# A change to a kernel

A Trainium2 kernel in raw Bass. Each change is traced through the code before it is run; then its result is given, and at the end why.

## The kernel

This version passes the check below. Parts that the changes do not touch are left out, as marked.

~~~python
from contextlib import ExitStack
import concourse.bass as bass
from concourse import mybir
ALU = mybir.AluOpType
ACT = mybir.ActivationFunctionType
F32 = mybir.dt.float32
F16 = mybir.dt.float16
I32 = mybir.dt.int32
U32 = mybir.dt.uint32
AX = mybir.AxisListType
RMAX = bass.bass_isa.ReduceOp.max
P = 128
# ... lines 13 to 15 left out
LN_SCALE = 2.0 ** 10
# ... lines 17 to 21 left out
class Steps:
    def __init__(self, eng, sem, call, per, start=0):
        self.eng, self.sem, self.per, self.n = eng, sem, per, 0
        self.base = call * per + start
    def step(self, instruction):
        instruction.then_inc(self.sem, 1)
        self.n += 1
        assert self.n <= self.per
    def wait(self):
        self.eng.wait_ge(self.sem, self.base + self.n)
    def link(self, instruction):
        self.step(instruction)
        self.wait()
def apart(eng, passed):
    eng.sem_inc(passed, 1)
# ... lines 37 to 42 left out
    def take(shape, dtype, at=None):
        n = 1
        for s in shape:
            n *= s
        words = n * (2 if dtype == F16 else 4) // 4
        a = off[0] if at is None else at
        if at is None:
            off[0] += words
        assert a + words <= arena.shape[1], (a + words, arena.shape)
        v = arena[:, a:a + words]
        if dtype != F32:
            v = v.bitcast(dtype)
        names = "abcdef"[:len(shape)]
        if len(shape) > 1:
            v = v.rearrange(f"p ({' '.join(names)}) -> p {' '.join(names)}",
                            **{names[i]: shape[i] for i in range(1, len(shape))})
        return v
    return take, off
class ExpertWeights:
    CH = 8
    SK = 6
    def __init__(self, nc, st, arena, at, w1, b1, w2):
        def sem(name):
            return st.enter_context(nc.semaphore(name))
        self.w1, self.b1, self.w2 = w1, b1, w2
        self.E, self.D, self.F = E, D, F = w1.shape
        self.KD, self.KF = D // P, F // P
        take, _ = cutter(arena[:, at:])
# ... lines 71 to 78 left out
        self.b1_loaded, self.b1_turned, self.en_made, self.init = (
            sem(s) for s in ("b1_loaded", "b1_turned", "en_made", "init3"))
# ... lines 81 to 83 left out
        self.pool_passed = sem("pool_passed_w")
    def load(self, sp, e, second):
        D, F, KF = self.D, self.F, self.KF
# ... lines 87 to 95 left out
    def reduce_max(self, pool, u):
        pool.wait_ge(self.mx_step, 5 * (u + 1))
        apart(pool, self.pool_passed)
        pool.partition_all_reduce(self.mw, self.mw, P, RMAX).then_inc(self.mx_all, 1)
    def max_part(self, dve, u, c):
        dve.wait_ge(self.raw_loaded[c], 16 * (u + 1))
        n = self.KD * self.F // 4
        s = Steps(dve, self.mx_step, u, 5)
        s.n = c
        s.step(dve.tensor_reduce(self.mw4[:, c:c + 1], self.raw[:, c * n:(c + 1) * n], AX.X, ALU.max,
                                 apply_absolute_value=True))
        if c == 3:
            s.wait()
            s.step(dve.tensor_reduce(self.mw, self.mw4, AX.X, ALU.max))
    def scales(self, dve, u, second):
        s = Steps(dve, self.s_step, u, self.SK)
        mw, wp2, hp2, hb = self.mw, self.wp2, self.hp2, self.hb
        dve.wait_ge(self.mx_all, u + 1)
        s.link(dve.tensor_scalar(mw, mw, TINY, None, ALU.max))
        s.link(dve.tensor_scalar(wp2.bitcast(I32), mw.bitcast(I32), EXPONENT, None, ALU.bitwise_and))
        if second:
            s.step(dve.tensor_scalar(self.s2.bitcast(I32), wp2.bitcast(I32), -1, float((254 + TOP) << 23),
                                     ALU.mult, ALU.add))
            s.link(dve.tensor_scalar(self.inv2, wp2, hp2[:, 0:1], 2.0 ** (-2 * TOP), ALU.mult, ALU.mult))
            s.n += 2
            dve.sem_inc(self.s_step, 2)
        else:
            s.step(dve.tensor_scalar(self.s1.bitcast(I32), wp2.bitcast(I32), -1, float((254 + TOP) << 23),
                                     ALU.mult, ALU.add))
            s.link(dve.scalar_tensor_tensor(out=hb, in0=mw, scalar=float(self.D), in1=self.mb, op0=ALU.mult,
                                            op1=ALU.add))
            s.link(dve.tensor_scalar(hp2.bitcast(I32), hb.bitcast(I32), EXPONENT, None, ALU.bitwise_and))
            dve.tensor_scalar(self.inv1, wp2, 2.0 ** -TOP / LN_SCALE, None, ALU.mult)
            s.link(dve.tensor_scalar(self.sh.bitcast(I32), hp2.bitcast(I32), -1, float((254 + TOP) << 23),
                                     ALU.mult, ALU.add))
    def split(self, second):
        return (self.w2s, self.s2) if second else (self.w1s, self.s1)
    def high_part(self, act, u, c, second):
        n = self.KD * self.F // self.CH
        w, sc = self.split(second)
        if c == 0:
            act.wait_ge(self.s_step, self.SK * u + 3)
        act.mul(w[:, 0, c * n:(c + 1) * n], self.raw[:, c * n:(c + 1) * n], sc[:, 0:1]).then_inc(self.s_hi, 1)
    def low_part(self, dve, u, c, second):
        n = self.KD * self.F // self.CH
        w, sc = self.split(second)
        dve.wait_ge(self.s_hi, self.CH * u + c + 1)
        dve.scalar_tensor_tensor(out=w[:, 1, c * n:(c + 1) * n], in0=self.raw[:, c * n:(c + 1) * n],
                                 scalar=sc[:, 0:1], in1=w[:, 0, c * n:(c + 1) * n], op0=ALU.mult,
                                 op1=ALU.subtract).then_inc(self.s_lo, 1)
class MergeOperands:
    def __init__(self, nc, st, arena, at, NB, w_qv, b_qv, g_x, g_f, w_r, b_r, hc):
        def sem(name):
            return st.enter_context(nc.semaphore(name))
        self.w_qv, self.b_qv, self.g_x, self.g_f, self.w_r, self.b_r, self.hc = w_qv, b_qv, g_x, g_f, w_r, b_r, hc
        self.D = D = w_qv.shape[1]
        self.KD = KD = D // P
        self.FT = FT = 3 * KD
        E = w_r.shape[1]
        take, off = cutter(arena)
        self.Wt = take([FT, 2, D], F16)
        late = take([2 * KD, D], F32)
        self.ft, self.x2 = [None] * 2, [None] * 2
# ... lines 159 to 166 left out
        take, _ = cutter(arena[:, at:])
        self.bqb, self.brb = take([D], F32), take([E], F32)
# ... lines 169 to 172 left out
        self.cY, self.cR, self.tx, self.tf, self.rw = (take([1], F32) for _ in range(5))
# ... lines 174 to 180 left out
        self.x_loaded = [sem("x2_loaded_0"), sem("x2_loaded_1")]
        self.y_done = sem("y_done")
# ... lines 183 to 211 left out
    def reduce_max(self, pool):
        pool.wait_ge(self.mx_router, 1)
        pool.wait_ge(self.mx_done, 4)
        pool.partition_all_reduce(self.mx, self.mx, P, RMAX).then_inc(self.mx_all, 1)
    def scales(self, dve):
        mx, t1, u, up2, sig, sc3 = self.mx, self.t1, self.u, self.up2, self.sig, self.sc3
        cinv = self.hc["ctx_inv"]
        dve.wait_ge(self.mx_all, 1)
        s = Steps(dve, self.prep, 0, 40)
        s.link(dve.scalar_tensor_tensor(out=t1[:, 0:1], in0=mx[:, 3:4], scalar=32.0, in1=mx[:, 0:1],
                                        op0=ALU.mult, op1=ALU.add))
        s.link(dve.tensor_scalar(t1[:, 0:1], t1[:, 0:1], 1 / LN_SCALE, TINY, ALU.mult, ALU.max))
        s.link(dve.scalar_tensor_tensor(out=t1[:, 1:2], in0=mx[:, 2:3], scalar=32.0, in1=mx[:, 1:2],
                                        op0=ALU.mult, op1=ALU.max))
        s.link(dve.scalar_tensor_tensor(out=u, in0=t1[:, 1:2], scalar=cinv, in1=t1[:, 0:1],
                                        op0=ALU.mult, op1=ALU.max))
        s.link(dve.tensor_scalar(up2.bitcast(I32), u.bitcast(I32), EXPONENT, None, ALU.bitwise_and))
        s.link(dve.tensor_scalar(sig.bitcast(I32), up2.bitcast(I32), -1, float((254 + TOP) << 23),
                                 ALU.mult, ALU.add))
        s.step(dve.tensor_scalar(sc3[:, 0:1], sig, 1 / LN_SCALE, None, ALU.mult))
        s.step(dve.tensor_scalar(sc3[:, 1:2], sig, cinv, None, ALU.mult))
        s.step(dve.tensor_scalar(sc3[:, 2:3], sig, cinv, 32.0, ALU.mult, ALU.mult))
        self.scaled = self.steps = s.n
# ... lines 235 to 244 left out
        s.step(dve.scalar_tensor_tensor(out=wrs[:, :, 1, :], in0=wr, scalar=rsc[:, 0:1], in1=wrs[:, :, 0, :],
                                        op0=ALU.mult, op1=ALU.subtract))
# ... lines 247 to 258 left out
        s.step(dve.scalar_tensor_tensor(out=self.W[0][:, k, :], in0=self.W[3][:, k, :],
                                        scalar=self.hcn[:, k:k + 1], in1=self.W[0][:, k, :], op0=ALU.mult,
                                        op1=ALU.add))
# ... lines 262 to 276 left out
    def merge(self, pe, q, out):
        pe.wait_ge(self.f_loaded[0], 16)
        for n, k in enumerate(self.ORDER):
            pe.wait_ge(self.w_lo, n + 1)
            for s, r in ((0, 0), (0, 1), (1, 0)):
                mm = pe.matmul(out[:, q, :], self.ft[0][:, k // self.KD, s, k % self.KD, q * P:(q + 1) * P],
                               self.Wt[:, k, r, :], start=(n + s + r == 0), stop=(n == self.FT - 1 and s == 1))
        mm.then_inc(self.y_done, 1)
# ... lines 285 to 290 left out
def attention(nc, st, ps, arena, cst, x, ctx, w_sim, b_sim, feats, rows, hc_out, mg):
    D = x.shape[1]
    KD = D // P
    NI, J = x.shape[0], ctx.shape[0]
    IB = 256
    NB = NI // IB
    QT = IB // P
    U = NI // P
    JT = -(-J // P)
    FT = mg.FT
    JR = J - (JT - 1) * P
    TC = 4
    CW = TC * P
    NC = -(-J // CW)
# ... lines 305 to 307 left out
    LAST = NC - 1
# ... lines 309 to 312 left out
    take, off = cutter(arena)
# ... lines 314 to 322 left out
    S = take([2, J + -J % 4], F32)
# ... lines 324 to 328 left out
    PT = take([LAST, 2 * TC, P], F16)
# ... lines 330 to 339 left out
    ew, ewt = take([U], F32), take([QT], F32)
# ... lines 341 to 347 left out
    stats, mv, sd, rs = take([QT, 6], F32), take([QT, 2], F32), take([QT], F32), take([QT], F32)
    gtop, ngt, f, fw = (take([1], F32) for _ in range(4))
    lneps, warm = take([1], F32), take([1], F32)
    ident, identf, onesf = cst["ident"], cst["identf"], cst["onesf"]
# ... lines 352 to 359 left out
    psY_first = ps[:, 2:4, :]
    psX, psH = ps[:, 0, 0:P], ps[:, 1, 0:KD + 1]
    def sem(name):
        return st.enter_context(nc.semaphore(name))
# ... lines 364 to 371 left out
    x_loaded, ln_step, ln_sd, ln_hi, ln_lo, e_out = (sem(s) for s in ("x_loaded", "ln_step", "ln_sd", "ln_hi", "ln_lo",
# ... lines 373 to 376 left out
    qk_done, scores_ready, max_done, m_step, exp_done, hi_done, p_ready, l_step, av_done = (
        sem(s) for s in ("qk_done", "scores_ready", "max_done", "m_step", "exp_done", "hi_done", "p_ready",
                         "l_step", "av_done"))
# ... lines 380 to 385 left out
    sp_passed, dve_passed = sem("sp_passed"), sem("dve_passed")
    mg.f_lo, mg.f_all = f_lo, 2 * U
    LK, EK = 3 * QT + 1, QT + 1
    RK, MK, GK, HK = 3, 2, 4, 7
# ... lines 390 to 396 left out
    def sync(sp):
# ... lines 398 to 449 left out
        def body(b, first=False, last=False, norms=True, loads=True, piece=None, early=False):
# ... lines 451 to 518 left out
        body(1, first=True, piece=(0, 1))
# ... lines 520 to 524 left out
        body(NB, last=True, norms=False, loads=False)
# ... lines 526 to 543 left out
    def vector(dve):
        def norm_stats(b):
# ... lines 546 to 549 left out
            s.wait()
# ... lines 551 to 561 left out
        def norm_lo(b):
            for q in range(QT):
                dve.wait_ge(ln_hi, QT * b + q + 1)
                dve.tensor_tensor(eh[:, q, 1, :], xrow(b, q), eh[:, q, 0, :], ALU.subtract).then_inc(ln_lo, 1)
        def norm_weight(b):
            s = Steps(dve, ew_step, b, EK)
            dve.wait_ge(ln_step, LK * (b + 1))
            for q in range(QT):
                if q:
                    s.wait()
# ... lines 572 to 578 left out
            s.wait()
            s.step(dve.tensor_scalar(ew[:, bass.ds(b * QT, QT)], ewt, 1 / LN_SCALE, bs[:, 0:1], ALU.mult, ALU.add))
        def query_rows(u, b, q, row, at):
            s = Steps(dve, row_step, u, RK, at)
            if not isinstance(u, int) or u:
                s.wait()
# ... lines 585 to 589 left out
        def query_lo(u, q, row):
            dve.wait_ge(row_hi, u + 1)
            dve.tensor_tensor(qh[:, q, 1, :], row, qh[:, q, 0, :], ALU.subtract).then_inc(row_step, 1)
# ... lines 593 to 626 left out
        def turned(j):
            dve.wait_ge(ct_done, j + 1)
            dve.tensor_copy(ctxT[:, :, j * P:(j + 1) * P], psT[j % 2]).then_inc(ct_out[j % 2], 1)
        def tail_low():
            low = slice(COPIES[1], COPIES[1] + JR)
            dve.wait_ge(ct_turned[LAST], 32)
# ... lines 633 to 641 left out
        def low(u, par, c):
            dve.wait_ge(hi_done, NC * u + c + 1)
# ... lines 644 to 648 left out
            else:
                dve.scalar_tensor_tensor(out=stl[:, 1, :], in0=p[:, 0:P], scalar=pscale[:, c:c + 1],
                                         in1=stl[:, 0, :], op0=ALU.mult, op1=ALU.subtract)
                dve.scalar_tensor_tensor(out=stl[:, 2, COPIES[2]:COPIES[2] + JR], in0=p[:, P:P + JR],
                                         scalar=pscale[:, c:c + 1], in1=stl[:, 2, 0:JR], op0=ALU.mult,
                                         op1=ALU.subtract).then_inc(p_ready, 1)
# ... lines 655 to 659 left out
        def pool_top(u, b, par):
            s = Steps(dve, hc_step, u, HK)
            if not isinstance(u, int) or u:
                s.wait()
# ... lines 664 to 683 left out
        def output_lows(u, q):
            for n, v in enumerate((hq, ehs)):
                dve.wait_ge(f_hi, 2 * u + n + 1)
                dve.tensor_tensor(feat[:, q, n, 1, :], v, feat[:, q, n, 0, :], ALU.subtract).then_inc(f_lo, 1)
        def half(b, i, first=False, last=False, norms=True):
            u = 2 * b + i
            par, old = i, 1 - i
# ... lines 691 to 764 left out
        s.link(dve.tensor_reduce(wmx, w23b, AX.X, ALU.max, apply_absolute_value=True))
        s.link(dve.scalar_tensor_tensor(out=bound, in0=wmx[:, 1:2], scalar=32.0, in1=wmx[:, 0:1],
                                        op0=ALU.mult, op1=ALU.add))
# ... lines 768 to 776 left out
        dve.tensor_copy(ident, identf).then_inc(eye, 1)
# ... lines 778 to 842 left out
        half(1, 0, first=True)
        half(1, 1, first=True)
# ... lines 845 to 857 left out
    def scalar(act):
# ... lines 859 to 867 left out
        def split_high(p):
# ... lines 869 to 871 left out
            act.activation(ctxN[:, 2 * p:2 * p + 2, 0, :], raw[:, 2 * p:2 * p + 2, :], ACT.Identity,
                           bias=zero[:, 0:1], scale=gscale[:, 2 * p // TC:2 * p // TC + 1]).then_inc(c_hi, 1)
        def query_high(u, q, row, ready):
# ... lines 875 to 877 left out
            act.copy(qh[:, q, 0, :], row).then_inc(row_hi, 1)
# ... lines 879 to 882 left out
        def norm_hi(b):
            if not isinstance(b, int) or b:
                act.wait_ge(e_out, 16 * b)
            for q in range(QT):
                act.wait_ge(ln_step, LK * b + 2 * QT + 2 + q)
                act.copy(eh[:, q, 0, :], xrow(b, q)).then_inc(ln_hi, 1)
        def scores(n, bank, par, c, freed=None):
# ... lines 890 to 893 left out
            act.activation(slot(par, c), psS[bank][:, 0:w], ACT.Identity, bias=zero[:, 0:1],
                           scale=sinv[:, c:c + 1]).then_inc(scores_ready, 1)
        def probabilities(u, par, c):
# ... lines 897 to 911 left out
            if c < LAST:
                act.activation(stage[:, c % 2, 0, :], p, ACT.Identity, bias=zero[:, 0:1], scale=pscale[:, c:c + 1])\
                   .then_inc(hi_done, 1)
            else:
                act.activation(stl[:, 0, :], p[:, 0:P], ACT.Identity, bias=zero[:, 0:1], scale=pscale[:, c:c + 1])
                to = stl[:, 2, 0:2 * 32].rearrange("p (r c) -> p r c", c=32)[:, :, 0:JR]
                act.activation(to, p[:, None, P:P + JR].broadcast_to([P, 2, JR]), ACT.Identity, bias=zero[:, 0:1],
                               scale=pscale[:, c:c + 1]).then_inc(hi_done, 1)
        def pool_weight(u):
            act.wait_ge(hc_step, HK * u + 3)
            act.activation(rw, tz, ACT.Exp, bias=npool[:, 0:1]).then_inc(hc_w, 1)
        def output_highs(u, q):
            for n, v in enumerate((hq, ehs)):
# ... lines 925 to 927 left out
                act.copy(feat[:, q, n, 0, :], v).then_inc(f_hi, 1)
        def half(b, i, first=False, last=False, norms=True):
            u = 2 * b + i
            par, old = i, 1 - i
# ... lines 932 to 953 left out
        def total_weight():
            act.wait_ge(hc_all, 2)
            act.activation(f, tz[:, 0:1], ACT.Exp, bias=ngt[:, 0:1]).then_inc(f_ready, 1)
        act.wait_ge(made, 4)
        act.activation(warm, zero, ACT.Sqrt, bias=lneps[:, 0:1], scale=1.0)
# ... lines 959 to 972 left out
        act.copy(qT[:, 0], psQ).then_inc(q0_ready, 1)
# ... lines 974 to 1010 left out
        half(1, 0, first=True)
        half(1, 1, first=True)
# ... lines 1013 to 1024 left out
    def tensor(pe):
# ... lines 1026 to 1059 left out
        def products(u, q, c, first=False):
# ... lines 1061 to 1064 left out
            for j in range(a, z):
# ... lines 1066 to 1068 left out
                for s, r in ((0, 0), (0, 1), (1, 0)):
                    turned = PT[:, c, s * TC + j - a, :] if c < LAST else PTl[:, s, :]
                    mm = pe.matmul(psO[q], turned, ctxN[:, j, r, :], start=(j + s + r == 0), stop=False)
            mm.then_inc(av_done, 1)
        def half(b, i, first=False, last=False):
# ... lines 1074 to 1128 left out
        half(1, 0, first=True)
        half(1, 1, first=True)
# ... lines 1131 to 1140 left out
def merge_and_route(nc, st, ps, arena, cst, x, feats, rows, x1_out, mg, ew):
    D = x.shape[1]
    KD = D // P
    NI = x.shape[0]
    IB = 256
    NB, QT = NI // IB, IB // P
    E = ew.E
    CAP = rows.shape[0] // E
# ... lines 1149 to 1166 stand in the diff
    lsum, lr = take([QT], F32), take([QT], F32)
    g2 = take([QT, 2], F32)
    m8, ix = take([QT, 8], F32), take([QT, 8], U32)
    ixf, ixc = take([2, QT], F32), take([2, QT], F32)
    oh = take([2, QT, E], F32)
    mask = take([QT, E], F16)
# ... lines 1173 to 1179 stand in the diff
    ident = cst["ident"]
    bqb, brb, wrs, cY, cR, tf = mg.bqb, mg.brb, mg.wrs, mg.cY, mg.cR, mg.tf
    psY, psY_first = [ps[:, 0:2, :], ps[:, 6:8, :]], ps[:, 2:4, :]
    psR = [ps[:, n, :].bitcast(F16).rearrange("p (c i) -> p c i", i=P) for n in (2, 5)]
# ... lines 1184 to 1186 left out
    def sem(name):
        return st.enter_context(nc.semaphore(name))
    made, start = sem("made2"), sem("start")
    f_loaded, x_loaded = mg.f_loaded, mg.x_loaded
    x_stored = [sem("x1_stored_0"), sem("x1_stored_1")]
    y_done = mg.y_done
# ... lines 1193 to 1202 stand in the diff
    RQ1, RQ = 9, 9 + 21
# ... lines 1204 to 1210 stand in the diff
            sp.wait_ge(x_stored[v], 16 * (n + 1))
            apart(sp, sp_passed)
        ew.load(sp, 0, False)
        with sp.Fori(0, NB // 2 - 1) as n:
            for v in range(2):
                sp.wait_ge(y_done, QT * (2 * n + v + 1))
                apart(sp, sp_passed)
                mg.load_feats(sp, feats, 2 * n + v + 2, v)
                store(2 * n + v, v, n)
                sp.wait_ge(y_step, YK * (2 * n + v + 1))
# ... lines 1221 to 1227 stand in the diff
    def gpsimd(pool):
        pool.wait_ge(mg.f_lo, mg.f_all)
        pool.memset(lneps, LN_EPS / LN_SCALE ** 2).then_inc(made, 1)
        pool.memset(trif, 1.0).then_inc(made, 1)
        pool.iota(tok, pattern=[[P, NI // P]], base=0, channel_multiplier=1).then_inc(made, 1)
        pool.iota(iota8, pattern=[[1, E]], base=0, channel_multiplier=0,
                  allow_small_or_imprecise_dtypes=True).then_inc(made, 1)
# ... lines 1235 to 1297 stand in the diff
            n = qs.stop - qs.start
            dve.wait_ge(logits, ready)
            s.link(dve.scalar_tensor_tensor(out=lg[:, qs], in0=psG[:, qs], scalar=cR[:, 0:1], in1=bcast(brb, n),
                                            op0=ALU.mult, op1=ALU.add))
            apart(dve, dve_passed)
            for q in range(qs.start, qs.stop):
                s.step(dve.max(m8[:, q, :], lg[:, q, :]))
            s.wait()
# ... lines 1306 to 1309 left out
            s.step(dve.tensor_tensor(lgx[:, qs, E:E + 2], m8[:, qs, 0:2], spread(m8[:, qs, 0], 2), ALU.subtract))
            s.wait()
            s.link(dve.tensor_copy(ixf[:, :, qs], ix[:, qs, 0:2].rearrange("p q k -> p k q")))
            for k in range(2):
                s.step(dve.tensor_tensor(oh[:, k, qs], bcast(iota8, n), spread(ixf[:, k, qs], E), ALU.is_equal))
# ... lines 1315 to 1323 stand in the diff
            s.link(dve.reciprocal(lr[:, qs], lsum[:, qs]))
# ... lines 1325 to 1332 stand in the diff
            dve.wait_ge(counted, passed)
            for q in range(first + 1, last + 1):
                s.link(dve.tensor_tensor(base[:, q, :], base[:, q - 1, :], psK[:, QT + q - 1, :], ALU.add))
            s.step(dve.tensor_tensor(count, base[:, last, :], psK[:, QT + last, :], ALU.add))
            s.link(dve.tensor_tensor(pos[:, qs], psK[:, qs], base[:, qs], ALU.add))
            for k in range(2):
                s.step(dve.tensor_tensor(ohp[:, k, qs], oh[:, k, qs], pos[:, qs], ALU.mult))
            s.wait()
            s.link(dve.tensor_reduce(pk[:, :, qs], ohp[:, :, qs], AX.X, ALU.add))
            s.step(dve.tensor_scalar(kp[:, :, qs], pk[:, :, qs], float(CAP), None, ALU.is_lt))
# ... lines 1343 to 1349 stand in the diff
            s.step(dve.scalar_tensor_tensor(out=info[:, :, 1:3], in0=wk[:, qs], scalar=tf[:, 0:1],
                                            in1=spread(wi[:, qs], 2), op0=ALU.mult, op1=ALU.mult))
            return s
# ... lines 1353 to 1362 stand in the diff
            assert s.n == RQ1
# ... lines 1364 to 1411 stand in the diff
        dve.wait_ge(ew.b1_loaded, 16)
# ... lines 1413 to 1524 stand in the diff
                for s, r in ((0, 0), (0, 1), (1, 0)):
                    mm = pe.matmul(psG[:, q, :], xT[:, q, s, k, :], wrs[:, k, r, :],
                                   start=(k + s + r == 0), stop=(k == KD - 1 and s == 1))
# ... lines 1528 to 1532 left out
        def counts(c):
            pe.wait_ge(r_step, RK * c + R1)
# ... lines 1535 to 1549 stand in the diff
                counts(b - 2)
            merge(b, v, 0, 6, FT, old)
# ... lines 1552 to 1558 stand in the diff
        def last_body():
            b = NB - 1
            pe.wait_ge(f_loaded[1], 16 * (NB // 2))
# ... lines 1562 to 1587 stand in the diff
    E, D, F, KD, KF, CH, SK = ew.E, ew.D, ew.F, ew.KD, ew.KF, ew.CH, ew.SK
    CAP = rows.shape[0] // E
    ST = CAP // P
    HALF = CAP // 2
    ROW = rows.shape[1]
    NT = out.shape[0]
    take, off = cutter(arena[:, :EARLY])
# ... lines 1595 to 1597 left out
    info = take([ST, 4], F32)
# ... lines 1599 to 1609 left out
    def sem(name):
        return st.enter_context(nc.semaphore(name))
# ... lines 1612 to 1616 left out
    sp_passed = sem("sp_passed_3")
    AK = 7
    def sync(sp):
# ... lines 1620 to 1622 left out
        def turn_rows(e):
            for h in range(2):
                sp.dma_start_transpose(XT.rearrange("p s k c -> p (s k) c")[:, :, h * HALF:(h + 1) * HALF],
                                       rows[bass.ds(e * CAP + h * HALF, HALF), 0:D].bitcast(F16))\
                    .then_inc(xt_loaded[h], 16)
# ... lines 1628 to 1635 stand in the diff
        sp.wait_ge(s_lo, CH)
        ew.load(sp, 0, True)
        with sp.Fori(0, E - 1) as e:
# ... lines 1639 to 1641 left out
            sp.wait_ge(s_lo, CH * (2 * e + 2))
# ... lines 1643 to 1645 left out
            sp.wait_ge(s_lo, CH * (2 * e + 3))
# ... lines 1647 to 1649 left out
    def gpsimd(pool):
        def add_rows(e, more=True):
            for t in range(ST):
                pool.wait_ge(o_scaled, ST * e + t + 1)
                apart(pool, ew.pool_passed)
                pool.indirect_dma_start(
                    out=out, out_offset=bass.IndirectOffsetOnAxis(ap=tk[1][:, t:t + 1], axis=0),
                    in_=oa[t % 2], in_offset=None, bounds_check=NT - 1, oob_is_err=False,
                    compute_op=ALU.add).then_inc(added, 16)
# ... lines 1659 to 1666 left out
    def vector(dve):
# ... lines 1668 to 1680 left out
        def layer_1(e, first=False):
            for f in range(KF):
# ... lines 1683 to 1693 left out
                dve.scalar_tensor_tensor(out=hT[:, f, 1, :], in0=h32[f % 2], scalar=sh[:, 0:1],
                                         in1=hT[:, f, 0, :], op0=ALU.mult, op1=ALU.subtract).then_inc(h_lo, 1)
        def layer_2(e, more=True):
            for t in range(ST):
# ... lines 1698 to 1703 left out
                dve.scalar_tensor_tensor(out=o32[t % 2], in0=psO[:, t % 2, :], scalar=inv2[:, 0:1], in1=b2b,
                                         op0=ALU.mult, op1=ALU.add).then_inc(o_bias, 1)
# ... lines 1706 to 1716 left out
        layer_1(0, first=True)
# ... lines 1718 to 1722 left out
    def scalar(act):
        def layer_1(e):
            for f in range(KF):
# ... lines 1726 to 1731 left out
                act.activation(h32[f % 2].rearrange("p (h i) -> p h i", h=2), psH[:, f % 2], ACT.Gelu,
                               bias=b1T[:, bass.ds(n, 1)], scale=inv1[:, 0:1]).then_inc(g_done, 1)
# ... lines 1734 to 1752 left out
    def tensor(pe):
        def layer_1(e):
            pe.wait_ge(s_lo, CH * (2 * e + 1))
# ... lines 1756 to 1768 left out
        def layer_2(e):
            pe.wait_ge(s_lo, CH * (2 * e + 2))
# ... lines 1771 to 1786 left out
def gated_layer(nc, x, ctx, g_x, g_f, w_sim, b_sim, w_qv, b_qv, w_r, b_r, w1, b1, w2, b2, out):
    x, ctx, out = (a.rearrange("o n d -> (o n) d") for a in (x, ctx, out))
    NI, D = x.shape
    E = w_r.shape[1]
    CAP = max(1, int(1.25 * NI / E))
    ROW = D + 4
    with ExitStack() as st:
        def sbuf(name, shape, dtype):
            return st.enter_context(nc.sbuf_tensor(name, shape, dtype))[:]
        arena = sbuf("arena", [P, 52400], F32)
# ... lines 1797 to 1800 left out
        ps = st.enter_context(nc.psum_tensor("ps", [P, 8, 512], F32))
        feats = nc.dram_tensor("feats", [NI, 3, 2, D], F16, kind="Internal").ap()
        rows = nc.dram_tensor("rows", [E * CAP, ROW], F32, kind="Internal").ap()
        mg = MergeOperands(nc, st, arena, SMALL, NI // 256, w_qv, b_qv, g_x, g_f, w_r, b_r, hc)
        sp_1, pool_1, dve_1, act_1, pe_1 = attention(nc, st, ps, arena[:, :SMALL], cst, x, ctx, w_sim, b_sim, feats,
                                                    rows, hc, mg)
# ... lines 1807 to 1813 stand in the diff
            sp_1(sp)
            sp_2(sp)
            sp_3(sp)
        @block.gpsimd
        def _(pool):
# ... lines 1819 to 1822 left out
        def _(dve):
# ... lines 1824 to 1827 left out
        def _(act):
# ... lines 1829 to 1832 left out
        def _(pe):
# ... lines 1834 to 1852 left out
~~~

## The check

Each version is built for the chip and then run in the instruction-level simulator with its race detector on. The run must end, and the outputs must be finite and agree with the reference within bounds. A version can fail by a data race, a semaphore race, a deadlock, NaN or inf, wrong values, a read of memory that it has not written, or a refusal by the build. The simulator fills memory that was never written with NaN and refuses most reads of bytes that still belong to an earlier tile.

## Change 1, to the kernel above

~~~diff
--- before.py
+++ after.py
@@ -1149,18 +1149,21 @@
     NS = E * CAP
     FT = mg.FT
     ROW = rows.shape[1]
-    LAST = 5
-    SPLITS = {5: (0, 1), 6: (2, 3), 7: (4, 5), 8: (6, 7)}
-    assert ew.CH == 8 and LAST == 5
+    MAXES = {4: 0, 5: 1, 6: 2, 7: 3}
+    SCALED = 8
+    SPLITS = {9: (0, 1), 10: (2, 3), 11: (4, 5), 12: (6, 7)}
+    assert ew.CH == 8
+    NR = 4
     FAR = 8192.0
     take, _ = cutter(arena[:, mg.end:EARLY])
     Wt = mg.Wt
     ft, x2 = mg.ft, mg.x2
     xn = take([QT, D], F32)
-    row = [take([QT, ROW], F32) for _ in range(3)]
+    row = [take([QT, ROW], F32) for _ in range(NR)]
     halves = [r.bitcast(F16) for r in row]
     xT = take([QT, 2, KD, P], F16)
-    stats, mv, sd, rs = take([QT, 6], F32), take([QT, 2], F32), take([QT], F32), take([QT], F32)
+    stats, mv = take([QT, 6], F32), take([QT, 2], F32)
+    sd, rs, shift = take([QT], F32), take([QT], F32), take([QT], F32)
     lneps = take([1], F32)
     iota8, tok = take([E], F32), take([NI // P], U32)
     lg, lgx, ex = take([QT, E], F32), take([QT, E + 2], F32), take([QT, E + 2], F32)
@@ -1173,7 +1176,7 @@
     count = take([E], F32)
     base, pos, ohp = take([QT, E], F32), take([QT, E], F32), take([2, QT, E], F32)
     pk, kp, tot, away = (take([2, QT], F32) for _ in range(4))
-    dsti = [take([2, QT], U32) for _ in range(3)]
+    dsti = [take([2, QT], U32) for _ in range(NR)]
     wk, wsum, wi = take([QT, 2], F32), take([QT], F32), take([QT], F32)
     tri, ones = take([P], F16), take([P], F16)
     trif = take([P], F32)
@@ -1193,10 +1196,15 @@
     y_step, sd_done, hi_done, turned, xt_ready, logits, e_done, r_step, counted = (sem(s) for s in (
         "y_step", "sd_done", "row_hi", "turned", "xt_ready", "logits", "e_done", "r_step",
         "counted"))
-    sent, row_free = [[sem(f"{name}_{v}") for v in range(2)] for name in ("sent", "row_free")]
-    sp_passed, dve_passed, pool_passed = (sem(f"{e}_passed_2") for e in ("sp", "dve", "pool"))
-    YK = 2 * QT + 2 * QT + 1 + 2 * QT
+    sent = [sem(f"sent_{r}") for r in range(NR)]
+    sp_passed, dve_passed, bias_last = sem("sp_passed_2"), sem("dve_passed_2"), sem("bias_last")
+    YQ = [QT + 1, QT + 3]
+    YN = QT + 2 * QT + QT
+    YK = YN + 2 + 2 * QT
+    YL = 7
     YB = YK * (NB - 1)
+    def earlier(b):
+        return 16 * 2 * QT * (b // NR)
     R1 = 7 + 2 * QT
     RK = R1 + 20 + QT
     RB = RK * (NB - 1)
@@ -1204,7 +1212,7 @@
     def sync(sp):
         sp.dma_start(ew.b1n, ew.b1.rearrange("e (f p) -> (e f) p", p=P)).then_inc(ew.b1_loaded, 16)
         def store(b, v, n):
-            sp.wait_ge(y_step, YK * b + 2 * QT)
+            sp.wait_ge(y_step, YK * b + YQ[1])
             apart(sp, sp_passed)
             sp.dma_start(x1_out[bass.ds(b * IB, IB), :].rearrange("(q p) d -> p q d", p=P), x2[v])\
                 .then_inc(x_stored[v], 16)
@@ -1221,7 +1229,7 @@
                 apart(sp, sp_passed)
                 mg.load_x(sp, x, 2 * n + v + 2, v)
         store(NB - 2, 0, NB // 2 - 1)
-        sp.wait_ge(y_step, YB + 9)
+        sp.wait_ge(y_step, YB + YL + 1)
         sp.dma_start(x1_out[(NB - 1) * IB:NB * IB, :].rearrange("(q p) d -> p q d", p=P), x2[1])\
             .then_inc(x_stored[1], 16)
         sp.wait_ge(x_stored[1], 16 * (NB // 2))
@@ -1235,63 +1243,57 @@
         pool.wait_ge(made, 4)
         pool.affine_select(out=trif, in_=trif, compare_op=ALU.is_gt, fill=0.0, base=0,
                            pattern=[[1, P]], channel_multiplier=-1).then_inc(made, 1)
-        pool.sem_inc(row_free[0], 1)
-        pool.sem_inc(row_free[1], 1)
         pool.iota(ew.en, pattern=[[1, E]], base=0, channel_multiplier=0,
                   allow_small_or_imprecise_dtypes=True).then_inc(ew.en_made, 1)
         pool.wait_ge(ew.init, 1)
         pool.partition_all_reduce(ew.mb, ew.mb, P, RMAX).then_inc(ew.en_made, 1)
-        def scatter(r, q, v):
+        def scatter(r, q):
             for k in range(2):
                 pool.indirect_dma_start(
                     out=rows, out_offset=bass.IndirectOffsetOnAxis(ap=dsti[r][:, k, q:q + 1], axis=0),
                     in_=row[r][:, q, :], in_offset=None, bounds_check=NS - 1, oob_is_err=False)\
-                    .then_inc(sent[v], 16)
-        def send_block(n, v):
-            pool.wait_ge(r_step, RK * (2 * n + v + 1))
-            apart(pool, pool_passed)
+                    .then_inc(sent[r], 16)
+        for b in range(NB - 1):
+            pool.wait_ge(r_step, RK * (b + 1))
+            if b >= 2:
+                pool.wait_ge(sent[(b - 2) % NR], earlier(b - 2) + 16 * 2 * QT)
             for q in range(QT):
-                scatter(v, q, v)
-        def send(n):
-            for v in range(2):
-                send_block(n, v)
-                pool.wait_ge(sent[v], 32 * QT * (n + 1))
-                pool.sem_inc(row_free[v], 1)
-        with pool.Fori(0, NB // 2 - LAST + 1) as n:
-            send(n)
-        ew.reduce_max(pool, 0)
-        with pool.Fori(NB // 2 - LAST + 1, NB // 2 - 1) as n:
-            send(n)
-        send_block(NB // 2 - 1, 0)
+                scatter(b % NR, q)
+            if b == SCALED - 3:
+                ew.reduce_max(pool, 0)
         for q in range(QT):
             pool.wait_ge(r_step, RB + RQ * (q + 1))
-            scatter(2, q, 1)
+            scatter((NB - 1) % NR, q)
     def vector(dve):
+        def add_bias(b, v, q):
+            s = Steps(dve, y_step, b, YK)
+            s.n = q
+            s.step(dve.tensor_tensor(x2[v][:, q, :], x2[v][:, q, :], bqb, ALU.add))
         def y_part(b, v, q, first=False):
             s = Steps(dve, y_step, b, YK)
-            s.n = 2 * q
-            s.link(dve.tensor_tensor(x2[v][:, q, :], x2[v][:, q, :], bqb, ALU.add))
+            s.n = YQ[q] - 1
+            s.wait()
             dve.wait_ge(y_done, QT * b + q + 1)
-            s.step(dve.scalar_tensor_tensor(out=x2[v][:, q, :], in0=(psY_first if first else psY[v])[:, q, :], scalar=cY[:, 0:1],
+            s.link(dve.scalar_tensor_tensor(out=x2[v][:, q, :], in0=(psY_first if first else psY[v])[:, q, :], scalar=cY[:, 0:1],
                                             in1=x2[v][:, q, :], op0=ALU.mult, op1=ALU.add))
-        def norm_part(b, v, n):
+            s.step(dve.bn_stats(stats[:, q, :], x2[v][:, q, :]))
+        def norm_part(b, v):
+            r = b % NR
             s = Steps(dve, y_step, b, YK)
-            s.n = 2 * QT
+            s.n = QT + 2 * QT
             s.wait()
-            for q in range(QT):
-                s.step(dve.bn_stats(stats[:, q, :], x2[v][:, q, :]))
-            s.wait()
-            apart(dve, dve_passed)
             for q in range(QT):
                 s.step(dve.bn_aggr(mv[:, q, :], stats[:, q, :]))
             dve.wait_ge(sd_done, b + 1)
             s.link(dve.reciprocal(rs, sd))
+            s.step(dve.scalar_tensor_tensor(out=shift, in0=mv[:, :, 0], scalar=-1.0, in1=rs, op0=ALU.mult, op1=ALU.mult))
             for q in range(QT):
                 s.step(dve.tensor_scalar(xn[:, q, :], x2[v][:, q, :], mv[:, q, 0:1], rs[:, q:q + 1],
                                          ALU.subtract, ALU.mult))
+            s.wait()
             for q in range(QT):
                 dve.wait_ge(hi_done, QT * b + q + 1)
-                s.step(dve.tensor_tensor(halves[v][:, q, D:2 * D], xn[:, q, :], halves[v][:, q, 0:D], ALU.subtract))
+                s.step(dve.tensor_tensor(halves[r][:, q, D:2 * D], xn[:, q, :], halves[r][:, q, 0:D], ALU.subtract))
             assert s.n == YK
         def route_1(base, qs, ready):
             s = Steps(dve, r_step, 0, RK, base)
@@ -1315,9 +1317,10 @@
             s.wait()
             s.step(dve.tensor_tensor(mask[:, qs], oh[:, 0, qs], oh[:, 1, qs], ALU.add))
             return s
-        def route_2(s, c, qs, v, exps, free, passed):
+        def route_2(s, c, qs, b, exps, passed):
             n = qs.stop - qs.start
-            info = row[v][:, qs, D:D + 4]
+            r = b % NR
+            info = row[r][:, qs, D:D + 4]
             first, last = qs.start, qs.stop - 1
             dve.wait_ge(e_done, exps)
             s.link(dve.tensor_reduce(lsum[:, qs], ex[:, qs, 0:E], AX.X, ALU.add))
@@ -1325,8 +1328,8 @@
             s.step(dve.tensor_tensor(g2[:, qs], ex[:, qs, E:E + 2], spread(lr[:, qs], 2), ALU.mult))
             s.step(dve.tensor_scalar(ixc[:, :, qs], ixf[:, :, qs], float(CAP), None, ALU.mult))
             s.step(dve.tensor_copy(base[:, first, :], count))
-            if free is not None:
-                dve.wait_ge(row_free[v], free)
+            if b >= NR:
+                dve.wait_ge(sent[r], earlier(b))
             s.step(dve.tensor_copy(info[:, :, 0:1].bitcast(U32).rearrange("p q o -> p (q o)"), tok[:, c]))
             s.step(dve.tensor_copy(info[:, :, 3], ixf[:, 0, qs]))
             s.wait()
@@ -1343,7 +1346,7 @@
             s.step(dve.tensor_scalar(away[:, :, qs], pk[:, :, qs], float(CAP), FAR, ALU.is_ge, ALU.mult))
             s.link(dve.tensor_tensor(tot[:, :, qs], pk[:, :, qs], ixc[:, :, qs], ALU.add))
             s.step(dve.tensor_tensor(wk[:, qs], kp[:, :, qs].rearrange("p k q -> p q k"), g2[:, qs], ALU.mult))
-            s.link(dve.tensor_tensor(dsti[v][:, :, qs], tot[:, :, qs], away[:, :, qs], ALU.add))
+            s.link(dve.tensor_tensor(dsti[r][:, :, qs], tot[:, :, qs], away[:, :, qs], ALU.add))
             s.link(dve.tensor_tensor(wsum[:, qs], wk[:, qs, 0], wk[:, qs, 1], ALU.add))
             s.link(dve.tensor_scalar(wsum[:, qs], wsum[:, qs], 1e-6, None, ALU.max))
             s.link(dve.reciprocal(wi[:, qs], wsum[:, qs]))
@@ -1353,10 +1356,10 @@
         def route_1_of(c):
             s = route_1(RK * c, slice(0, QT), c + 1)
             assert s.n == R1
-        def route_2_of(c, v, n):
+        def route_2_of(c):
             s = Steps(dve, r_step, c, RK)
             s.n = R1
-            s = route_2(s, bass.ds(c * QT, QT), slice(0, QT), v, c + 1, n + 1, c + 1)
+            s = route_2(s, slice(c * QT, (c + 1) * QT), slice(0, QT), c, c + 1, c + 1)
             assert s.n == RK, (s.n, RK)
         def route_1_last(q):
             s = route_1(RB + RQ * q, slice(q, q + 1), NB + q)
@@ -1364,48 +1367,51 @@
         def route_2_last(q):
             s = Steps(dve, r_step, 0, RK, RB + RQ * q)
             s.n = RQ1
-            s = route_2(s, slice((NB - 1) * QT + q, (NB - 1) * QT + q + 1), slice(q, q + 1), 2, NB + q, None, NB + q)
+            s = route_2(s, slice((NB - 1) * QT + q, (NB - 1) * QT + q + 1), slice(q, q + 1), NB - 1, NB + q, NB + q)
             assert s.n == RQ, (s.n, RQ)
-        def pre_last():
-            s = Steps(dve, y_step, NB - 1, YK + 1)
-            for q in range(QT):
-                s.step(dve.tensor_tensor(x2[1][:, q, :], x2[1][:, q, :], bqb, ALU.add))
         def rows_last(q):
-            s = Steps(dve, y_step, 0, YK + 1, YB)
-            s.n = 2 + 6 * q
-            s.wait()
+            s = Steps(dve, y_step, 0, YL * QT, YB)
+            s.n = YL * q
+            dve.wait_ge(bias_last, q + 1)
             dve.wait_ge(y_done, QT * (NB - 1) + q + 1)
             s.link(dve.scalar_tensor_tensor(out=x2[1][:, q, :], in0=psY[1][:, q, :], scalar=cY[:, 0:1],
                                             in1=x2[1][:, q, :], op0=ALU.mult, op1=ALU.add))
             s.link(dve.bn_stats(stats[:, q, :], x2[1][:, q, :]))
-            apart(dve, dve_passed)
             s.step(dve.bn_aggr(mv[:, q, :], stats[:, q, :]))
         def norm_last(q):
-            s = Steps(dve, y_step, 0, YK + 1, YB)
-            s.n = 2 + 6 * q + 3
+            s = Steps(dve, y_step, 0, YL * QT, YB)
+            s.n = YL * q + 3
             dve.wait_ge(sd_done, NB + q)
             s.link(dve.reciprocal(rs[:, q:q + 1], sd[:, q:q + 1]))
-            s.step(dve.tensor_scalar(xn[:, q, :], x2[1][:, q, :], mv[:, q, 0:1], rs[:, q:q + 1],
+            s.step(dve.scalar_tensor_tensor(out=shift[:, q:q + 1], in0=mv[:, q, 0:1], scalar=-1.0, in1=rs[:, q:q + 1],
+                                            op0=ALU.mult, op1=ALU.mult))
+            s.link(dve.tensor_scalar(xn[:, q, :], x2[1][:, q, :], mv[:, q, 0:1], rs[:, q:q + 1],
                                      ALU.subtract, ALU.mult))
-        def lows_last(q):
             dve.wait_ge(hi_done, QT * (NB - 1) + q + 1)
-            dve.tensor_tensor(halves[2][:, q, D:2 * D], xn[:, q, :], halves[2][:, q, 0:D], ALU.subtract)\
-               .then_inc(y_step, 1)
-        s = Steps(dve, start, 0, 6)
+            r = (NB - 1) % NR
+            s.step(dve.tensor_tensor(halves[r][:, q, D:2 * D], xn[:, q, :], halves[r][:, q, 0:D], ALU.subtract))
+        s = Steps(dve, start, 0, 8)
         s.step(dve.memset(ones, 1.0))
         s.step(dve.memset(count, 0.0))
-        for v in range(3):
-            s.step(dve.memset(row[v][:, :, D:D + 4], 0.0))
-        def body(b, v, n, routed=2):
+        for r in range(NR):
+            s.step(dve.memset(row[r][:, :, D:D + 4], 0.0))
+        def body(b):
+            v, n = b % 2, b // 2
             dve.wait_ge(x_loaded[v], 16 * (n + 1))
-            if routed == 2:
-                route_2_of(b - 2, v, n - 1)
-            y_part(b, v, 0, not routed)
-            if routed:
+            for q in range(QT):
+                add_bias(b, v, q)
+            if b >= 2:
+                route_2_of(b - 2)
+            y_part(b, v, 0, not b)
+            if b:
                 route_1_of(b - 1)
-            y_part(b, v, 1, not routed)
-            norm_part(b, v, n)
-        body(0, 0, 0, routed=0)
+            if b == NB - 2:
+                dve.wait_ge(x_loaded[1], 16 * (NB // 2))
+                for q in range(QT):
+                    dve.tensor_tensor(x2[1][:, q, :], x2[1][:, q, :], bqb, ALU.add).then_inc(bias_last, 1)
+            y_part(b, v, 1, not b)
+            norm_part(b, v)
+        body(0)
         dve.wait_ge(made, 5)
         s.step(dve.tensor_copy(tri, trif))
         s.wait()
@@ -1413,112 +1419,98 @@
         dve.tensor_reduce(ew.mb, ew.b1n, AX.X, ALU.max, apply_absolute_value=True).then_inc(ew.init, 1)
         dve.wait_ge(ew.b1_turned, 1)
         dve.tensor_copy(ew.b1T, psB).then_inc(ew.init, 1)
-        body(1, 1, 0, routed=1)
-        with dve.Fori(1, NB // 2 - LAST) as n:
-            body(2 * n, 0, n)
-            body(2 * n + 1, 1, n)
-        dve.wait_ge(ew.en_made, 2)
-        for n in range(NB // 2 - LAST, NB // 2):
-            for v in range(2):
-                if 2 * n + v == NB - 1:
-                    break
-                body(2 * n + v, v, n)
-                m = 2 * (n - NB // 2 + LAST) + v
-                if m < 4:
-                    ew.max_part(dve, 0, m)
-                for c in SPLITS.get(m, ()):
-                    ew.low_part(dve, 0, c, False)
-                if m == 4:
-                    ew.scales(dve, 0, False)
-        dve.wait_ge(x_loaded[1], 16 * (NB // 2))
-        pre_last()
-        route_2_of(NB - 3, 1, NB // 2 - 2)
+        for b in range(1, NB - 1):
+            body(b)
+            if b in MAXES:
+                ew.max_part(dve, 0, MAXES[b])
+            for c in SPLITS.get(b, ()):
+                ew.low_part(dve, 0, c, False)
+            if b == SCALED:
+                dve.wait_ge(ew.en_made, 2)
+                ew.scales(dve, 0, False)
+        route_2_of(NB - 3)
         rows_last(0)
         route_1_of(NB - 2)
         norm_last(0)
-        lows_last(0)
-        route_2_of(NB - 2, 0, NB // 2 - 1)
+        route_2_of(NB - 2)
         route_1_last(0)
         rows_last(1)
         norm_last(1)
-        lows_last(1)
         route_2_last(0)
         route_1_last(1)
         route_2_last(1)
     def scalar(act):
-        def body(b, v, n, routed=True):
-            if routed:
-                c = b - 1
-                for q in range(QT):
-                    act.wait_ge(turned, QT * c + q + 1)
-                    act.copy(xT[:, q].rearrange("p s k i -> p (s k) i"), psR[q]).then_inc(xt_ready, 1)
-                act.wait_ge(r_step, RK * c + 3 + 2 * QT)
-                act.activation(ex, lgx, ACT.Exp).then_inc(e_done, 1)
-            act.wait_ge(y_step, YK * b + 4 * QT)
-            act.activation(sd, mv[:, :, 1], ACT.Sqrt, bias=lneps[:, 0:1], scale=1 / LN_SCALE ** 2)\
-               .then_inc(sd_done, 1)
-            act.wait_ge(row_free[v], n + 1)
-            for q in range(QT):
-                act.wait_ge(y_step, YK * b + 4 * QT + 2 + q)
-                act.copy(halves[v][:, q, 0:D], xn[:, q, :]).then_inc(hi_done, 1)
         def copy_turned(c, q):
             act.wait_ge(turned, QT * c + q + 1)
             act.copy(xT[:, q].rearrange("p s k i -> p (s k) i"), psR[q]).then_inc(xt_ready, 1)
-        def rows_last(q):
-            act.wait_ge(y_step, YB + 2 + 6 * q + 3)
+        def exp_of(c):
+            act.wait_ge(r_step, RK * c + 3 + 2 * QT)
+            act.activation(ex, lgx, ACT.Exp).then_inc(e_done, 1)
+        def body(b):
+            v, r = b % 2, b % NR
+            if b:
+                for q in range(QT):
+                    copy_turned(b - 1, q)
+                exp_of(b - 1)
+            act.wait_ge(y_step, YK * b + YN)
+            act.activation(sd, mv[:, :, 1], ACT.Sqrt, bias=lneps[:, 0:1], scale=1 / LN_SCALE ** 2)\
+               .then_inc(sd_done, 1)
+            if b >= NR:
+                act.wait_ge(sent[r], earlier(b))
+            act.wait_ge(y_step, YK * b + YN + 2)
+            for q in range(QT):
+                act.activation(halves[r][:, q, 0:D], x2[v][:, q, :], ACT.Identity, bias=shift[:, q:q + 1],
+                               scale=rs[:, q:q + 1]).then_inc(hi_done, 1)
+        def sd_last(q):
+            act.wait_ge(y_step, YB + YL * q + 3)
             act.activation(sd[:, q:q + 1], mv[:, q, 1:2], ACT.Sqrt, bias=lneps[:, 0:1], scale=1 / LN_SCALE ** 2)\
                .then_inc(sd_done, 1)
-            act.wait_ge(y_step, YB + 2 + 6 * q + 5)
-            act.copy(halves[2][:, q, 0:D], xn[:, q, :]).then_inc(hi_done, 1)
+        def high_last(q):
+            r = (NB - 1) % NR
+            if q == 0:
+                act.wait_ge(sent[r], earlier(NB - 1))
+            act.wait_ge(y_step, YB + YL * q + 5)
+            act.activation(halves[r][:, q, 0:D], x2[1][:, q, :], ACT.Identity, bias=shift[:, q:q + 1],
+                           scale=rs[:, q:q + 1]).then_inc(hi_done, 1)
         def exp_last(q):
             act.wait_ge(r_step, RB + RQ * q + 5)
             act.activation(ex[:, q], lgx[:, q], ACT.Exp).then_inc(e_done, 1)
-        def tail():
-            for q in range(QT):
-                copy_turned(NB - 2, q)
-            rows_last(0)
-            act.wait_ge(r_step, RK * (NB - 2) + 3 + 2 * QT)
-            act.activation(ex, lgx, ACT.Exp).then_inc(e_done, 1)
-            copy_turned(NB - 1, 0)
-            rows_last(1)
-            exp_last(0)
-            copy_turned(NB - 1, 1)
-            exp_last(1)
         act.wait_ge(made, 1)
-        body(0, 0, 0, routed=False)
-        body(1, 1, 0)
-        with act.Fori(1, NB // 2 - LAST) as n:
-            body(2 * n, 0, n)
-            body(2 * n + 1, 1, n)
-        for n in range(NB // 2 - LAST, NB // 2):
-            for v in range(2):
-                if 2 * n + v == NB - 1:
-                    break
-                body(2 * n + v, v, n)
-                m = 2 * (n - NB // 2 + LAST) + v
-                for c in SPLITS.get(m, ()):
-                    ew.high_part(act, 0, c, False)
-        tail()
+        for b in range(NB - 1):
+            body(b)
+            for c in SPLITS.get(b, ()):
+                ew.high_part(act, 0, c, False)
+        for q in range(QT):
+            copy_turned(NB - 2, q)
+        sd_last(0)
+        exp_of(NB - 2)
+        high_last(0)
+        copy_turned(NB - 1, 0)
+        exp_last(0)
+        sd_last(1)
+        high_last(1)
+        copy_turned(NB - 1, 1)
+        exp_last(1)
     def tensor(pe):
         def merge(b, v, q, k0, k1, old=True):
             if old and k0 == 0:
-                pe.wait_ge(y_step, YK * (b - 2) + 2 * q + 2)
+                pe.wait_ge(y_step, YK * (b - 2) + YQ[q])
             for k in range(k0, k1):
                 for s, r in ((0, 0), (0, 1), (1, 0)):
                     mm = pe.matmul(psY[v][:, q, :], ft[v][:, k // KD, s, k % KD, q * P:(q + 1) * P], Wt[:, k, r, :],
                                    start=(k + s + r == 0), stop=(k == FT - 1 and s == 1))
             if k1 == FT:
                 mm.then_inc(y_done, 1)
-        def turn_tile(v, q):
+        def turn_tile(r, q):
             for s in range(2):
                 for k in range(KD):
                     mm = pe.transpose(psR[q][:, s * KD + k, :],
-                                      halves[v][:, q, s * D + k * P:s * D + (k + 1) * P], ident)
+                                      halves[r][:, q, s * D + k * P:s * D + (k + 1) * P], ident)
             mm.then_inc(turned, 1)
-        def turn_rows(c, v):
+        def turn_rows(c, r):
             for q in range(QT):
-                pe.wait_ge(y_step, YK * c + 5 * QT + 2 + q)
-                turn_tile(v, q)
+                pe.wait_ge(y_step, YK * c + YN + 2 + QT + q + 1)
+                turn_tile(r, q)
         def router_tile(c, q):
             pe.wait_ge(xt_ready, QT * c + q + 1)
             for k in range(KD):
@@ -1535,15 +1527,15 @@
             pe.matmul(psK[:, 0:QT, :], tri, mask, start=True, stop=True)
             pe.matmul(psK[:, QT:2 * QT, :], ones, mask, start=True, stop=True).then_inc(counted, 1)
         def turn_last(q):
-            pe.wait_ge(y_step, YB + 2 + 6 * (q + 1))
-            turn_tile(2, q)
+            pe.wait_ge(y_step, YB + YL * (q + 1))
+            turn_tile((NB - 1) % NR, q)
         def router_last(q):
             router_tile(NB - 1, q).then_inc(logits, 1)
         def counts_last(q):
             pe.wait_ge(r_step, RB + RQ * q + RQ1)
             pe.matmul(psK[:, q, :], tri, mask[:, q], start=True, stop=True)
             pe.matmul(psK[:, QT + q, :], ones, mask[:, q], start=True, stop=True).then_inc(counted, 1)
-        def body(b, v, n, old=True):
+        def body(b, v, n, r, old=True):
             pe.wait_ge(f_loaded[v], 16 * (n + 1))
             merge(b, v, 0, 0, 6, old)
             if old:
@@ -1552,7 +1544,7 @@
             if not old:
                 pe.wait_ge(ew.b1_loaded, 16)
                 pe.transpose(psB, ew.b1n, cst["identf"]).then_inc(ew.b1_turned, 1)
-            turn_rows(b - 1, 1 - v)
+            turn_rows(b - 1, r)
             merge(b, v, 1, 0, 6, old)
             router(b - 1)
             merge(b, v, 1, 6, FT, old)
@@ -1562,26 +1554,25 @@
             merge(b, 1, 0, 0, 5)
             counts(NB - 3)
             merge(b, 1, 0, 5, 9)
-            turn_rows(NB - 2, 0)
+            turn_rows(NB - 2, (NB - 2) % NR)
             merge(b, 1, 0, 9, FT)
-            merge(b, 1, 1, 0, 3)
             router(NB - 2)
-            merge(b, 1, 1, 3, 6)
+            merge(b, 1, 1, 0, 6)
             counts(NB - 2)
             merge(b, 1, 1, 6, 8)
             turn_last(0)
-            merge(b, 1, 1, 8, 10)
+            merge(b, 1, 1, 8, 11)
             router_last(0)
-            merge(b, 1, 1, 10, FT)
+            merge(b, 1, 1, 11, FT)
             counts_last(0)
             turn_last(1)
             router_last(1)
             counts_last(1)
-        body(1, 1, 0, old=False)
-        with pe.Fori(1, NB // 2 - 1) as n:
-            body(2 * n, 0, n)
-            body(2 * n + 1, 1, n)
-        body(NB - 2, 0, NB // 2 - 1)
+        body(1, 1, 0, 0, old=False)
+        with pe.Fori(0, (NB - 4) // NR) as m:
+            for i in range(NR):
+                body(NR * m + 2 + i, i % 2, 2 * m + 1 + i // 2, (1 + i) % NR)
+        body(NB - 2, 0, NB // 2 - 1, (NB - 3) % NR)
         last_body()
     return sync, gpsimd, vector, scalar, tensor, sent
 def experts(nc, st, ps, arena, cst, ew, b2, rows, out, sent, rows_sent):
@@ -1628,8 +1619,8 @@
         def load_b2(e):
             sp.dma_start(b2b, b2[bass.ds(e, 1), :].partition_broadcast(P).rearrange("p o d -> p (o d)"))\
                 .then_inc(b2_loaded, 16)
-        for v in range(2):
-            sp.wait_ge(sent[v], 16 * rows_sent)
+        for r in sent:
+            sp.wait_ge(r, 16 * rows_sent)
         turn_rows(0)
         load_info(0)
         load_b2(0)
@@ -1807,7 +1798,7 @@
         ew = ExpertWeights(nc, st, arena, EARLY, w1, b1, w2)
         sp_2, pool_2, dve_2, act_2, pe_2, sent = merge_and_route(nc, st, ps, arena, cst, x, feats, rows, out, mg, ew)
         sp_3, pool_3, dve_3, act_3, pe_3 = experts(nc, st, ps, arena, cst, ew, b2, rows, out,
-                                                  sent, NI // P)
+                                                  sent, 2 * (NI // P) // len(sent))
         block = st.enter_context(nc.Block())
         @block.sync
         def _(sp):
~~~

### Trace

**Step 1. Hunks in order.**
- Constants: `MAXES`, `SCALED = 8` and `SPLITS` are now keyed by block. `NR = 4` gives a fourth `row` and `dsti`, and `shift` [QT] is new.
- Semaphores: `sent` has one per ring slot. `row_free` and `pool_passed` go and `bias_last` comes. `YQ`, `YN`, `YK`, `YL` renumber `y_step`.
- SP: the store thresholds change.
- Pool: the loop is unrolled, with waits on `sent`.
- DVE: `add_bias` is split out, `bn_stats` moves into `y_part`, `shift` is computed, `route_2` waits on `sent`, and the tail is rewritten.
- ACT: the high half is computed straight from `x2` with `rs` and `shift`.
- PE: thresholds, ring index and last-block order change.
- Experts: the `sent` wait covers four semaphores.

**Step 2. Sizes.** `psR` views one 2 KiB bank as F16, 1024 elements. With `2 * KD` chunks of 128, KD = 4 fills it, so D = 512 at most; QT = 2. NB is not printed. The loop `Fori(0, (NB - 4) // NR)` covers b = 2..NB-3 only if NB is a multiple of 4, and `SPLITS` needs NB-2 >= 12, so NB = 16 is used below. One row adds 2·516 words, with `shift` 2 and `dsti` 4: 1038 words, about 4.1 KiB. `EARLY` and `mg.end` are left out, so the fit and the overlap with attention's buffers cannot be formed.

**Step 3. `y_step` in a normal block.** YQ = [3, 5], YN = 8, YK = 14.
- `add_bias` gives 1, 2. `y_part(0)` waits for 2; the sum is 3 (linked) and `bn_stats` 4. `y_part(1)` waits for 4; sum 5, stats 6.
- `norm_part` waits for 6; `bn_aggr` gives 7, 8; reciprocal 9 (linked), `shift` 10, `xn` 11, 12, a wait, and the lows 13, 14. `assert s.n == YK` holds.
- ACT's Sqrt waits for 8 and the high half for 10, so `rs` and `shift` are written.
- PE `turn_rows` waits for 8+2+2+q+1 = 13+q, the low of tile q.
- `merge` reuses `psY[v][:, q]` after `YQ[q]`, the step that read it.
- The store waits for 5, when both tiles of `x2` are final.

**Step 4. ACT now reads `x2`. Can SP reload it too early?** SP loads block b+2 after `y_step >= YK * (b + 1)`. Steps 13 and 14 each follow `dve.wait_ge(hi_done, ...)`, which the ACT read increments. The reload is ordered. The same chain protects `rs` and `shift`: block b+1 writes them on DVE after DVE has met both `hi_done` values of block b. `sd` is rewritten only after the next block's step 8, past the old reciprocal.

**Step 5. Is the ring reused while a scatter still reads it?** Block b writes `row[b % 4]`. ACT waits `sent[r] >= 64 * (b // 4)` before the high half. DVE's low half follows through `hi_done`. `route_2` has its own wait before `info` and `dsti[r]`. For b = 6 this is `sent[2] >= 64`, block 2's four DMAs in full; for b = 15 it is 192, blocks 3, 7 and 11.

Can increments of a later block on the ring fill the count? In its loop over blocks 0 to 14 Pool waits for all of block b-2 before block b, so block 8's DMAs start after block 4's 64 have arrived. Four DMAs share a semaphore, but only their full sum is awaited, which meets the Trainium skill's rule that an intermediate value says nothing about which bytes landed. The dropped initial `row_free` increments served only waits that went as well.

PE reads `halves[r]` too; ACT met `turned` for earlier blocks in `copy_turned` before it rewrites the slot.

At `route_2_last(1)` tile 0's scatter of block 15 may be running, but its `dsti` columns and row are those of q = 0, disjoint from q = 1.

**Step 6. Final counts.** Each slot takes 4 blocks of 4 DMAs, 16·16 = 256. SP waits 16·(2·32//4) = 256. They agree.

**Step 7. Does Pool's `reduce_max` block the ring?** After block 5, Pool waits for `mx_step` 5, which DVE gives after body 7. Before that, DVE body 7 runs `route_2_of(5)` and needs block 1's `sent`; ACT body 7 needs block 3's. Both are issued earlier. DVE body 8 needs block 2 and ACT block 4, also issued. `scales` then waits for `mx_all` from Pool, which is free to run. `en_made` reaches 2 early in Pool's program. High parts 0 and 1 follow ACT body 9 and need `s_step` 3 from body 8. No cycle closes.

**Step 8. The early bias of block 15.** In DVE body 14 the wait is `x_loaded[1] >= 128`. SP's last loop trip (b = 13) needs `y_done` 28, the store of block 13 and `y_step` 196, all from body 13. So `x2[1]` arrives without body 14. `rows_last(q)` waits `bias_last >= q + 1`, incremented in order on DVE.

**Step 9. Tail order across engines.**
- `rows_last(0)` gives 1, 2, 3; ACT `sd_last(0)` raises `sd_done` to 16. DVE `route_1_of(14)` needs PE `router(14)`, which needs ACT's copies, issued first.
- ACT `exp_of(14)`, then `high_last(0)` at `YB + 5`; DVE had `norm_last(0)` in between, so 4 and 5 are given. The low is 7, and PE `turn_last(0)` waits for 7.
- PE then merges to 11; `router_last(0)` waits for `copy_turned(15, 0)`, next on ACT. DVE `route_1_last(0)` follows `route_2_of(14)`, whose `counted` 15 PE issued before `turn_last(0)`.
- PE finishes the merge, so `y_done` 32 releases `rows_last(1)`. ACT `exp_last(0)` needs only `route_1_last(0)`, ahead of it. `counts_last(0)` likewise.
- The last store waits `YB + 8`, the second tile's sum. All waits are met.

**Step 10. PE indices.** `r = (1 + i) % 4` equals (b-1) % 4 for b = 4m+2+i, and `n = 2m + 1 + i // 2` equals b//2. `body(14, 0, 7, 1)` and `turn_rows(14, 2)` fit.

Is `router(14)` now early for its bank? It still follows `turn_rows(14)`, which needs all of body 14, hence DVE's `route_1_of(13)` read of `psG`. The banks of `psG` and `psK` are left out.

**Step 11. Values and operands.** High is x·rs − mean·rs in F16, low is `xn` minus that high, so rounding differences fall into the low. A per-partition bias and scale are legal on ACTIVATE. `start` counts 2+4+1 = 7, within 8.

**Step 12. Removed `apart` calls.** Those in `send_block` and `norm_part` stood by loop-register counts, now constants. The one in `rows_last` stood by a constant already; `bn_aggr` follows a plain wait there now. What the builder wants there is not printed.

**Step 13. Weighing.** No fault is found in printed lines. The riskiest new access is ACT's read of `x2`, closed by `dve.wait_ge(hi_done, QT * b + q + 1)` before the last `y_step` counts; the ring is closed by `sent[r]` with `earlier(b)`. What stays open is the arena shift of 1038 words and the dropped `apart`. The forecast is a pass.

Verdict before the run: it passes the check (chance of passing: 76 in 100).

### Result

The version passed the check.

## Why change 1 passed

A near version failed with a data race:

~~~text
RaceCondition: Single-core race (core 0)
WRITE(arena) without proper synchronization with prior op READ(arena) that updates x1_stored_0 to 128, but this WRITE only waited on x1_stored_0 >= 112. The prior op is SDMA packets on HWDGE queue of SP (qSPDynamicHW) engines 0,1,2,3,4,5,6,7,8,9,10,11,12,13,14,15 (#427 on engine 0).
Prior Instruction I-808 :  SP DMACopy out=[dt.float32@out_set+1835008:[[512, 128], [65536, 2], [1, 512]]] in=[dt.float32@arena_set+13312:[[52400, 128], [512, 2], [1, 512]]] queue=qSPDynamicHW mode=Copy oob_is_err=True cce_op=AluOpType.bypass single_packet=False ant_dge_precooked=True  update:S[x1_stored_0]+=16
[cut]
~~~

From that version to this one (the hunks that bear on the fault; 5 others are left out):

~~~diff
--- before.py
+++ after.py
@@ -1198,5 +1198,5 @@
         "counted"))
     sent = [sem(f"sent_{r}") for r in range(NR)]
-    sp_passed, dve_passed = sem("sp_passed_2"), sem("dve_passed_2")
+    sp_passed, dve_passed, bias_last = sem("sp_passed_2"), sem("dve_passed_2"), sem("bias_last")
     YQ = [QT + 1, QT + 3]
     YN = QT + 2 * QT + QT
@@ -1371,9 +1371,7 @@
             assert s.n == RQ, (s.n, RQ)
         def rows_last(q):
-            s = Steps(dve, y_step, 0, YL * QT + QT, YB)
-            s.n = QT
-            if q == 0:
-                s.wait()
-            s.n = QT + YL * q
+            s = Steps(dve, y_step, 0, YL * QT, YB)
+            s.n = YL * q
+            dve.wait_ge(bias_last, q + 1)
             dve.wait_ge(y_done, QT * (NB - 1) + q + 1)
             s.link(dve.scalar_tensor_tensor(out=x2[1][:, q, :], in0=psY[1][:, q, :], scalar=cY[:, 0:1],
@@ -1411,5 +1409,5 @@
                 dve.wait_ge(x_loaded[1], 16 * (NB // 2))
                 for q in range(QT):
-                    add_bias(NB - 1, 1, q)
+                    dve.tensor_tensor(x2[1][:, q, :], x2[1][:, q, :], bqb, ALU.add).then_inc(bias_last, 1)
             y_part(b, v, 1, not b)
             norm_part(b, v)
~~~

The easiest place to break is block 14 (`b == NB - 2`), where DVE adds the bias of block 15 between `y_part(b, v, 0, not b)` and `y_part(b, v, 1, not b)`. All `y_step` thresholds of a block assume that only that block's own steps count.

In the near version `add_bias(NB - 1, 1, q)` stepped `y_step` there. Block 14 starts at 14·14 = 196; its own bias adds and tile 0's two steps reach 200, and the two early adds reach 202. The store of block 14 waits for `YK * b + YQ[1]` = 201, meant to be tile 1's sum, so it could start before DVE wrote that sum to `x2[0]`.

The message fits: the store's offset 1835008 is 14·256·512, it takes `x1_stored_0` to 128, and the unordered WRITE had waited only for 112. That WRITE is likely tile 1's `scalar_tensor_tensor`; the part of the message printed here does not name it.

Here the early adds use `.then_inc(bias_last, 1)`, and `dve.wait_ge(bias_last, q + 1)` guards their reader. So 201 can come only from tile 1's linked sum. The deciding rule, from the code and the message, is that a count proves a step only if no other increment can supply it.

On a chip. No chip run of this version is shown, and a pass in the simulator leaves that open.

The trace in hindsight. The forecast was right. Step 3's recount (sum of tile 1 at 5, store waits for 5) and Step 8's `bias_last` line carry it. Step 8 checked that `x2[1]` arrives and that the reader waits, but did not say why the early adds must stay off `y_step`: they would lift block 14 from 200 to 202, past 201. The assumed NB = 16 agrees with the message (128 = 16·8 stores). Step 2's fit and overlap, Step 10's banks of `psG` and `psK`, and Step 12's dropped `apart` rested on left-out lines or builder behaviour; the pass settles them for this check only.

To carry over. When a step of a later block is moved ahead into an earlier block's sequence, recount every wait on the semaphore it increments: if it shares the earlier block's counter, its increments can meet a threshold meant for a step not yet done.
